# A change to a kernel

A Trainium2 kernel in Tile. Each change is traced through the code before it is run; then its result is given, and at the end why.

## The inputs

From the reference program:

~~~python
kernel_name = 'mk_recurrent_d4_jaxref_r8_984bf0'
~~~

The reference program's inputs, by name, type and shape:

~~~text
L0_attn_x: float32 [1, 2048, 128]
L0_attn_Wq: float32 [128, 128]
L0_attn_bq: float32 [128]
L0_attn_Wk: float32 [128, 128]
L0_attn_bk: float32 [128]
L0_attn_Wv: float32 [128, 128]
L0_attn_bv: float32 [128]
L0_attn_Wo: float32 [128, 128]
L0_attn_bo: float32 [128]
L0_ffn_weight: float32 [128, 128]
L0_ffn_aux_weight1: float32 [128, 128]
L0_ffn_aux_weight2: float32 [128, 128]
L0_ffn_bias: float32 [128]
L1_attn_Wq: float32 [128, 128]
L1_attn_bq: float32 [128]
L1_attn_Wk: float32 [128, 128]
L1_attn_bk: float32 [128]
L1_attn_Wv: float32 [128, 128]
L1_attn_bv: float32 [128]
L1_ffn_router_weight: float32 [32, 128]
L1_ffn_e_score_bias: float32 [32]
L1_ffn_gate_up_proj: float32 [32, 128, 128]
L1_ffn_down_proj: float32 [32, 128, 64]
L1_ffn_shared_gate_w: float32 [128, 128]
L1_ffn_shared_up_w: float32 [128, 128]
L1_ffn_shared_down_w: float32 [128, 128]
L2_attn_W_qkv: float32 [384, 128]
L2_attn_b_qkv: float32 [384]
L2_ffn_Wg: float32 [128, 24]
L2_ffn_W1: float32 [24, 128, 512]
L2_ffn_b1: float32 [24, 512]
L2_ffn_W2: float32 [24, 512, 128]
L2_ffn_b2: float32 [24, 128]
L2_ffn_ln_hid_w: float32 [4, 512]
L2_ffn_ln_hid_b: float32 [4, 512]
L2_ffn_ln_out_w: float32 [128]
L2_ffn_ln_out_b: float32 [128]
L3_attn_qw: float32 [128, 128]
L3_attn_kw: float32 [128, 128]
L3_attn_vw: float32 [128, 128]
L3_attn_ow: float32 [128, 128]
L3_ffn_Wr: float32 [128, 8]
L3_ffn_br: float32 [8]
L3_ffn_W1: float32 [8, 128, 512]
L3_ffn_b1: float32 [8, 512]
L3_ffn_W2: float32 [8, 512, 128]
L3_ffn_b2: float32 [8, 128]
~~~

## The kernel

This version passes the check below. Parts that the changes do not touch are left out, as marked.

~~~python
import math
from contextlib import ExitStack, contextmanager
from itertools import chain
import concourse.bass as bass
import concourse.tile as tile
from concourse import mybir
from concourse.masks import make_identity
from concourse._compat import with_exitstack
from concourse.two_stream_order import TwoStreamOrderEnforcer
F32 = mybir.dt.float32
FR = mybir.dt.float32r
BF16 = mybir.dt.bfloat16
F16 = mybir.dt.float16
I32 = mybir.dt.int32
U32 = mybir.dt.uint32
AF = mybir.ActivationFunctionType
ALU = mybir.AluOpType
AX = mybir.AxisListType
PSUM = bass.MemoryType.PSUM
DRAM = bass.MemoryType.DRAM
P = 128
T = 2048
NT = T // P
CH = 512
NCH = T // CH
TPC = CH // P
NH = 16
HD = 8
VW = HD + 1
SCALE = HD ** -0.5
EXP_RANGE = 70.0
LATER = 10**6
POOLMASK = 2
LOW1 = 2
GUBUFS = 4
STEP1 = 4.0
OLT = 2
W1BUFS = 5
W2BUFS = 5
HGBUFS = 4
XSBUFS = 12
PROBS3 = 8
KBUFS3 = 5
NHEADS3 = 1
V_RANGE = 1.0e4
BIG = 3.0e38
COLS = ("L0_attn_bq", "L0_attn_bk", "L1_attn_bq", "L1_attn_bk", "L2_bq", "L2_bk")
COLS2 = [f"{n}{c}_{f}" for n in "wb" for c in range(4) for f in range(4)]
ROWS = (("L0_attn_bv", P), ("L0_attn_bo", P), ("L0_ffn_bias", P), ("L1_attn_bv", P), ("L1_ffn_e_score_bias", 32),
        ("L2_bv", P), ("L2_ffn_ln_out_w", P), ("L2_ffn_ln_out_b", P), ("L3_ffn_br", 8))
W_L0 = ("L0_attn_Wk", "L0_attn_Wq", "L0_attn_Wv", "L0_attn_Wo", "L0_ffn_weightT", "L0_ffn_aux_weight1T", "L0_ffn_aux_weight2")
W_L1 = ("L1_attn_Wq", "L1_attn_Wk", "L1_attn_Wv")
class Net:
    def __init__(self, ctx, tc, io, out):
        self.tc, self.nc, self.io, self.out = tc, tc.nc, io, out
        self.ctx = ctx
        self.phase, self.phases = None, 0
        self.hdram = {}
        nc = self.nc
        pool = lambda name, bufs, **kw: ctx.enter_context(tc.tile_pool(name=name, bufs=bufs, **kw))
        self.const = pool("const", 1)
        self.state = pool("state", 1)
        self.small = pool("small", 2)
        self.dram = pool("dram", 1, space=DRAM)
        self.ps_m = pool("ps_m", 1, space=PSUM)
        self.banks({"s": 4})
        self.x = self.state.tile([P, NT, P], F32, name="x")
        self.ident = self.const.tile([P, P], F32, name="ident")
        make_identity(nc, self.ident)
        self.descend = self.const.tile([P, 24], F32, name="descend")
        nc.gpsimd.iota(self.descend, pattern=[[-1, 24]], base=24, channel_multiplier=0, allow_small_or_imprecise_dtypes=True)
    def load_constants(self):
        nc, io = self.nc, self.io
        cols = self.const.tile([P, len(COLS) + len(COLS2)], F32, name="cols")
        nc.sync.dma_start(cols, io["cols"])
        self.col = {n: cols[:, i : i + 1] for i, n in enumerate((*COLS, *COLS2))}
        total = sum(n for _, n in ROWS)
        rows = self.const.tile([P, total], F32, name="rows")
        nc.sync.dma_start(rows, io["rows"].partition_broadcast(P))
        self.row, at = {}, 0
        for n, w in ROWS:
            self.row[n] = rows[:, at : at + w]
            at += w
    @staticmethod
    def zip(*streams):
        at = [[0.0, i, s] for i, s in enumerate(streams)]
        while at:
            now = min(at)
            took = next(now[2], None)
            if took is None:
                at.remove(now)
            else:
                now[0] += took
    @contextmanager
    def later(self, offset):
        self.tc.cur_priority += offset
        yield
        self.tc.cur_priority -= offset
    def banks(self, tags):
        if self.phase:
            self.phase.close()
        self.phase = ExitStack()
        self.phases += 1
        self.ps_s = self.phase.enter_context(self.tc.tile_pool(name=f"ps_s{self.phases}", bufs=1, space=PSUM))
        self.ps_bufs = tags
    def psum_s(self, name, tag="s"):
        return self.ps_s.tile([P, CH], F32, tag=tag, name=name, bufs=self.ps_bufs[tag])
    def psum_m(self, name, tag="f"):
        if tag in self.ps_bufs:
            return self.psum_s(name, tag)
        return self.ps_m.tile([P, CH], F32, tag=tag, name=name, bufs=2 if tag == "f" else 1)
    def load(self, pool, name, shape, src):
        t = pool.tile(shape, F32, name=name)
        self.nc.sync.dma_start(t, src)
        return t
    def rsqrt(self, tag, out, v, n, eps):
        nc = self.nc
        a = self.small.tile([P, n], F32, tag=f"rs_a{tag}", name="rs_a")
        y = self.small.tile([P, n], I32, tag=f"rs_y{tag}", name="rs_y")
        t = self.small.tile([P, n], F32, tag=f"rs_t{tag}", name="rs_t")
        nc.vector.tensor_scalar_add(a, v, eps)
        nc.vector.tensor_scalar(y, a.bitcast(I32), 1, None, op0=ALU.logical_shift_right)
        nc.vector.tensor_scalar(y, y, -1.0, float(0x5F3759DF), op0=ALU.mult, op1=ALU.add)
        cur = y.bitcast(F32)
        for i in range(3):
            nc.vector.tensor_tensor(t, cur, cur, op=ALU.mult)
            nc.vector.scalar_tensor_tensor(t, t, -0.5, a, op0=ALU.mult, op1=ALU.mult)
            nc.vector.scalar_tensor_tensor(out if i == 2 else cur, t, 1.5, cur, op0=ALU.add, op1=ALU.mult)
    def layernorm(self, tag, dst, src, n, eps=1e-5):
        nc = self.nc
        st = self.small.tile([P, n, 6], F32, tag=f"ln_st{tag}", name="ln_st")
        mv = self.small.tile([P, n, 2], F32, tag=f"ln_mv{tag}", name="ln_mv")
        rs = self.small.tile([P, n], F32, tag=f"ln_rs{tag}", name="ln_rs")
        for i in range(n):
            nc.vector.bn_stats(st[:, i, :], src[:, i, :])
            nc.vector.bn_aggr(mv[:, i, :], st[:, i, :])
        self.rsqrt(tag, rs, mv[:, :, 1], n, eps)
        for i in range(n):
# ... lines 139 to 142 left out
    def norm_chunk(self, layer, c, pool, tag="f"):
# ... lines 144 to 148 left out
        for i in range(TPC):
            nc.tensor.transpose(pt[:, i * P : (i + 1) * P], xn[:, i, :], self.ident)
        nc.scalar.copy(xnT, pt)
        return xn, xnT
    def tokens_matmul(self, name, xnT, w, n=P, tag="f"):
        ps = self.psum_m(name, tag)
        for i in range(TPC):
            self.nc.tensor.matmul(ps[:, i * n : (i + 1) * n], xnT[:, i * P : (i + 1) * P], w, start=True, stop=True)
        return ps[:, : TPC * n].rearrange("p (t f) -> p t f", f=n)
    def gate(self, pool, name, arg, bufs=1):
        nc = self.nc
        u = pool.tile([P, TPC, P], F32, tag="gate", name=name, bufs=bufs)
        nc.scalar.activation(u, arg, AF.Tanh, scale=0.5)
# ... lines 162 to 167 left out
    def softmax_rows(self, wk, out, logits, n, tag):
# ... lines 169 to 171 left out
        nc.vector.tensor_tensor(out, logits, mx.unsqueeze(2).to_broadcast([P, TPC, n]), op=ALU.subtract)
        nc.scalar.activation(out, out, AF.Exp)
        nc.vector.tensor_reduce(mx, out, AX.X, ALU.add)
        nc.vector.reciprocal(mx, mx)
        nc.vector.tensor_tensor(out, out, mx.unsqueeze(2).to_broadcast([P, TPC, n]), op=ALU.mult)
    def first_max(self, wk, oh, vals, E, tag, c):
# ... lines 178 to 180 left out
        spread = lambda t: t.unsqueeze(2).to_broadcast([P, TPC, E])
        nc.vector.tensor_reduce(mx, vals, AX.X, ALU.max)
        nc.vector.tensor_tensor(eq, vals, spread(mx), op=ALU.is_equal)
        nc.vector.tensor_tensor(eq, eq, self.descend[:, 24 - E :].unsqueeze(1).to_broadcast([P, TPC, E]), op=ALU.mult)
# ... lines 185 to 189 left out
    def tri_mask(self, pool, name, below, above):
        m = pool.tile([P, P], F32, name=name)
        self.nc.gpsimd.memset(m, below)
        self.nc.gpsimd.affine_select(out=m, in_=m, pattern=[[-1, P]], compare_op=ALU.is_ge,
                                     fill=above, base=0, channel_multiplier=1)
        return m
    def heads_fill(self, layer):
        nc = self.nc
        self.hdram[layer] = [self.dram.tile([P, 4, T], F32, name=f"{n}d{layer}") for n in "kq"]
        with self.tc.tile_pool(name=f"fill{layer}", bufs=1) as pool:
# ... lines 200 to 202 left out
            for k, d in enumerate(self.hdram[layer]):
                nc.sync.dma_start(d[:, 3, :].rearrange("p (c n) -> p c n", n=CH),
                                  fill[:, 1 - k, :].unsqueeze(1).to_broadcast([P, NCH, CH]))
    def heads_init(self, ctx, layer, side, kbufs, probs, qbufs=2):
        nc, tc = self.nc, self.tc
        pool = lambda name, bufs: ctx.enter_context(tc.tile_pool(name=f"{name}{layer}", bufs=bufs, side=side))
        self.hp_w = pool("hwork", 1)
        self.hp = hp = pool("heads", 1)
        self.hp_p = pool("probs", probs)
        self.hname = layer
        self.kbufs = kbufs
        self.qbuf, self.qn = [], 0
        self.pending = None
        for _ in range(qbufs):
            self.add_q(hp)
        self.v = hp.tile([P, NCH, TPC * NH * VW + 32], F32, name=f"v{layer}")
        self.v5 = self.v[:, :, : TPC * NH * VW].rearrange("p c (t h w) -> p c t h w", h=NH, w=VW)
        self.norms = hp.tile([P, 3, NCH], F32, name=f"norms{layer}")
        self.head_sel = hp.tile([P, NH], BF16, name=f"head_sel{layer}")
        self.kd, self.qd = self.hdram[layer]
        self.od = [self.dram.tile([CH, CH], F32, name=f"od{layer}_{c}") for c in range(NCH)]
        sel = self.hp_w.tile([P, NH], F32, tag="sel", name=f"sel{layer}")
        nc.vector.tensor_reduce(sel, self.ident.rearrange("p (h d) -> p h d", d=HD), AX.X, ALU.add)
        nc.vector.tensor_copy(self.head_sel, sel)
        for c in range(NCH):
            nc.gpsimd.memset(self.v5[:, c, :, :, HD:], 1.0)
        nc.gpsimd.memset(self.v[:, :, TPC * NH * VW :], 0.0)
        nc.gpsimd.memset(self.norms, 0.0)
    def split(self, hi, lo, src, bias=None):
        nc = self.nc
        if bias is None:
# ... lines 234 to 238 left out
    def store_part(self, tp, c, k, kq, bias=None, bufs=1):
        nc = self.nc
        cs = slice(c * CH, (c + 1) * CH)
        pt = tp.tile([P, 2, CH], FR, tag="parts", name=f"parts{self.hname}_{c}_{k}")
# ... lines 243 to 247 left out
        else:
            nc.sync.dma_start(self.qd[:, 0:2, cs], pf[:, 0:1, :].to_broadcast([P, 2, CH]))
            nc.sync.dma_start(self.qd[:, 2, cs], pf[:, 1, :])
        sq = tp.tile([P, CH], BF16, tag="sq", name=f"sq{self.hname}_{c}_{k}", bufs=bufs)
        nc.gpsimd.tensor_tensor(sq, pf[:, 0, :], pf[:, 0, :], op=ALU.mult)
        return sq
    def store_norm(self, c, k, sq, tag="f"):
        nc = self.nc
        pn = self.psum_m(f"pnorm{self.hname}_{c}_{k}", tag)
        nc.tensor.matmul(pn[:NH, :], self.head_sel, sq, start=True, stop=True)
        nc.vector.tensor_reduce(self.norms[:NH, k, c : c + 1], pn[:NH], AX.X, ALU.max)
    def store_v(self, c, src, bias=None):
# ... lines 260 to 262 left out
        if bias is None:
            nc.vector.tensor_copy(dst, src)
        else:
            nc.vector.tensor_tensor(
                dst, src, bias.rearrange("p (h d) -> p h d", d=HD).unsqueeze(1).to_broadcast([P, TPC, NH, HD]), op=ALU.add)
        nc.vector.tensor_reduce(self.norms[:, 2, c : c + 1], dst, AX.XYZ, ALU.max, apply_absolute_value=True)
    def range_flag(self, scale):
# ... lines 270 to 275 left out
        nc.vector.tensor_scalar(b, b, 1.02 * (scale / EXP_RANGE) ** 2, None, op0=ALU.mult)
        nc.vector.scalar_tensor_tensor(b, top[:, 2:3], 1.0 / V_RANGE, b, op0=ALU.mult, op1=ALU.max)
        pb = self.psum_m("rf_ps")
        nc.tensor.transpose(pb[:1, :P], b, self.ident)
# ... lines 280 to 284 left out
    def load_k(self, name, g, c):
        k = self.hp.tile([P, CH], FR, tag="kaug", name=f"kaug{self.hname}_{name}_{g}_{c}", bufs=self.kbufs)
# ... lines 287 to 289 left out
    def add_q(self, pool):
        q = pool.tile([P, 4, CH], FR, name=f"qt{self.hname}_{len(self.qbuf)}")
        self.nc.gpsimd.memset(q.bitcast(F32), 0.0)
        self.qbuf.append(q)
# ... lines 294 to 303 left out
    def exact_shift(self, causal, kaug=None):
        nc = self.nc
        shift = self.qd.rearrange("(h d) r n -> d h r n", d=HD)
        with self.tc.tile_pool(name="shifts", bufs=2) as sp:
            if causal:
                mask = self.tri_mask(sp, "xs_mask", 0.0, -1.0e30)
            for g in range(4):
                ka = kaug[g] if kaug else [self.load_k("x", g, c) for c in range(NCH)]
                for c in range(NCH):
                    qt = self.next_q(c, g)
                    nk = c + 1 if causal else NCH
                    neg = sp.tile([P, TPC, 4], F32, tag="neg", name=f"neg{g}_{c}")
                    for i in range(TPC):
                        mx = sp.tile([P, 4, NCH], F32, tag="smx", name=f"smx{g}_{c}_{i}")
                        for j in range(4):
                            for kc in range(nk):
                                n = (i + 1) * P if causal and kc == c else CH
                                s = self.psum_m(f"sx{g}_{c}_{i}_{j}_{kc}")
                                nc.tensor.matmul(s, qt[:, j, i * P : (i + 1) * P], ka[kc],
# ... lines 323 to 325 left out
                                nc.vector.tensor_reduce(mx[:, j, kc : kc + 1], s[:, :n], AX.X, ALU.max)
                        nc.vector.tensor_reduce(neg[:, i, :], mx[:, :, :nk], AX.X, ALU.max, negate=True)
                    pt = self.psum_m(f"sxt{g}_{c}")
                    for i in range(TPC):
                        nc.tensor.transpose(pt[:4, i * P : (i + 1) * P], neg[:, i, :], self.ident)
                    hi = sp.tile([4, CH], FR, tag="shi", name=f"shi{g}_{c}")
                    lo = sp.tile([4, CH], FR, tag="slo", name=f"slo{g}_{c}")
                    self.split(hi, lo, pt[:4, :])
                    for k, part in enumerate((hi, lo)):
                        nc.sync.dma_start(shift[k][4 * g : 4 * g + 4, 3, c * CH : (c + 1) * CH], part.bitcast(F32))
    def heads_group(self, c, g, ka, qt, scale, causal):
        nc = self.nc
        nk = TPC * (c + 1) if causal else NT
        av = []
        def apply_v(kt, o, ps):
            if kt == 0:
                av.append(self.psum_m(f"av{self.hname}_{c}_{g}", tag="av"))
            for j in range(4):
                at = (kt % TPC * NH + 4 * g + j) * VW
                yield nc.tensor.matmul(av[0][32 * j : 32 * j + 32, o:], self.v[:, kt // TPC, at : at + 32], ps[j][:, o:],
                                       start=(kt == 0), stop=(kt == nk - 1), skip_group_check=True)
            if kt == nk - 1:
                ev = self.hp_w.tile([P, CH], F32, tag="ev", name=f"ev{self.hname}_{c}_{g}", bufs=2)
                nc.vector.tensor_copy(ev, av[0])
                nc.sync.dma_start(self.od[c][P * g : P * (g + 1), :], ev)
        for kt in range(nk):
            o = max(0, kt * P - c * CH) if causal else 0
            ps, scores = [], []
            for j in range(4):
                s = self.psum_s(f"s{self.hname}_{c}_{g}_{kt}_{j}", "s" if "s" in self.ps_bufs else "a")
                scores.append(nc.tensor.matmul(s[:, o:], ka[kt // TPC][:, kt % TPC * P : (kt % TPC + 1) * P], qt[:, j, o:],
                                               start=True, stop=True))
                p = self.hp_p.tile([P, CH], F32, tag="p", name=f"p{self.hname}_{c}_{g}_{kt}_{j}")
                nc.scalar.activation(p[:, o:], s[:, o:], AF.Exp, scale=scale)
                if causal and kt * P >= c * CH:
                    if c < POOLMASK:
                        nc.gpsimd.affine_select(out=p[:, o : o + P], in_=p[:, o : o + P], pattern=[[1, P]],
                                                compare_op=ALU.is_ge, fill=0.0, base=0, channel_multiplier=-1)
                    else:
                        nc.vector.copy_predicated(p[:, o : o + P], *self.mask3)
                ps.append(p)
            if self.pending:
                self.order.add_trailing(list(self.pending))
            else:
                self.order = TwoStreamOrderEnforcer(self.tc, min_lead=1)
            self.order.add_leading(scores)
            self.pending = apply_v(kt, o, ps)
            yield 2.0 * (CH - o) / CH
    def flush_heads(self):
        if self.pending:
            self.order.add_trailing(list(self.pending))
        self.pending = None
    def heads_output(self, c):
        nc = self.nc
        ol = self.hp_w.tile([P, 2, CH], F32, tag="ol", name=f"ol{self.hname}_{c}")
        src = self.od[c].rearrange("(h w) n -> h w n", w=32)
        nc.sync.dma_start(ol[:, 0, :], src[:, :HD, :])
        nc.sync.dma_start(ol[:, 1, :], src[:, HD : HD + 1, :].to_broadcast([NH, HD, CH]))
        for i in range(0, CH, P * OLT):
            a = slice(i, i + P * OLT)
            nc.vector.reciprocal(ol[:, 1, a], ol[:, 1, a])
            nc.vector.tensor_tensor(ol[:, 0, a], ol[:, 0, a], ol[:, 1, a], op=ALU.mult)
        return ol[:, 0, :]
    def open0(self, ctx):
        wp = ctx.enter_context(self.tc.tile_pool(name="w0", bufs=1))
        self.wp0 = wp
        wt = self.load(wp, "w0", [P, len(W_L0), P], self.io["w0"])
        self.w0 = {n: wt[:, i, :] for i, n in enumerate(W_L0)}
        self.heads_fill(0)
        self.heads_init(ctx, 0, None, 4 * NCH, 10)
    def start0(self):
        nc, w = self.nc, self.w0
        self.kaug0 = [[] for _ in range(4)]
        self.gd0 = []
        self.wf0 = self.ffn0_weight(self.wp0, w)
        with self.tc.tile_pool(name="parts0", bufs=2) as tp:
            squares = []
            for c in range(NCH):
                _, xnT = self.norm_chunk(0, c, tp)
                for k, n in enumerate("kq"):
                    kq = self.psum_m(f"kq0_{c}_{k}", "s" if c == 0 else "y")
                    nc.tensor.matmul(kq, w[f"L0_attn_W{n}"], xnT, start=True, stop=True)
                    squares.append((c, k, self.store_part(tp, c, k, kq, self.col[f"L0_attn_b{n}"], 2 * NCH)))
                for g in range(4):
                    self.kaug0[g].append(self.load_k("", g, c))
                self.store_v(c, self.tokens_matmul(f"pv{c}", xnT, w["L0_attn_Wv"]), self.row["L0_attn_bv"])
                z = self.tokens_matmul(f"pz{c}", xnT, self.wf0)
                a = tp.tile([P, TPC, P], F32, tag="ffn", name=f"ffn0_{c}")
                nc.vector.tensor_tensor(a, z, self.row["L0_ffn_bias"].unsqueeze(1).to_broadcast([P, TPC, P]), op=ALU.add)
                nc.scalar.activation(a, a, AF.Tanh)
                gd = self.dram.tile([P, TPC, P], F32, name=f"gd0_{c}")
                nc.sync.dma_start(gd, a)
                self.gd0.append(gd)
            for a in squares:
                self.store_norm(*a)
        flag = self.range_flag(SCALE)
        for g in range(4):
            self.zip(self.heads_group(0, g, self.kaug0[g], self.next_q(0, g), SCALE, False))
        self.flush_heads()
        self.q0 = self.next_q(1, 0)
        flag = nc.values_load(flag[0:1, 0:1], min_val=0, max_val=1)
        with self.tc.If(flag):
            self.exact_shift(False, self.kaug0)
            for g in range(4):
                self.zip(self.heads_group(0, g, self.kaug0[g], self.next_q(0, g), SCALE, False))
            self.flush_heads()
            self.load_q(self.q0, 1, 0)
            self.qn = self.qbuf.index(self.q0) + 1
    def heads0(self, c, g):
        qt = self.q0 if c == 1 and g == 0 else self.next_q(c, g)
        yield from self.heads_group(c, g, self.kaug0[g], qt, SCALE, False)
    def out0(self, c):
        nc, w = self.nc, self.w0
        po = self.tokens_matmul(f"po{c}", self.heads_output(c), w["L0_attn_Wo"], tag="y")
        s = self.hp_w.tile([P, TPC, P], F32, tag="s_tok", name=f"s_tok{c}")
        nc.vector.tensor_tensor(s, po, self.row["L0_attn_bo"].unsqueeze(1).to_broadcast([P, TPC, P]), op=ALU.add)
        a = self.hp_w.tile([P, TPC, P], F32, tag="ffn0", name=f"f0{c}")
        nc.sync.dma_start(a, self.gd0[c])
        self.gated_add(c, s, self.gate(self.hp_w, f"g0{c}", a))
    def ffn0_weight(self, wp, w):
        nc = self.nc
        pf = self.psum_m("pf")
        nc.tensor.matmul(pf[:, :P], w["L0_ffn_aux_weight1T"], w["L0_ffn_aux_weight2"], start=True, stop=True)
        a12 = wp.tile([P, P], F32, name="a12")
        nc.vector.tensor_copy(a12, pf[:, :P])
        pf2 = self.psum_m("pf2")
        nc.tensor.matmul(pf2[:, :P], w["L0_ffn_weightT"], a12, start=True, stop=True)
        wf = wp.tile([P, P], F32, name="wf")
        nc.vector.tensor_copy(wf, pf2[:, :P])
        return wf
    def open1(self, ctx):
        io = self.io
        sb = ctx.enter_context(self.tc.tile_pool(name="l1", bufs=1, side="right"))
# ... lines 459 to 466 left out
        self.later1 = sb.tile([P, NT], F32, name="later1")
        nc.gpsimd.iota(self.later1, pattern=[[-P, NT]], base=T - P, channel_multiplier=0, allow_small_or_imprecise_dtypes=True)
        self.cap1 = sb.tile([P, NT], F32, name="cap1")
        nc.gpsimd.memset(self.cap1, 0.0)
        nc.gpsimd.memset(self.cap1[:, NT - 1 :], BIG)
    def split1(self):
        nc = self.nc
        self.gu1 = []
        for e in range(17):
            raw = self.wk1.tile([P, TPC, P], F32, tag="th", name=f"gu_raw{e}")[:, :2, :]
            parts = self.wk1.tile([P, 2, 2, P], FR, tag="gu1", name=f"gu_parts{e}", bufs=GUBUFS)
            for i, t in enumerate(("gate", "up")):
                nc.sync.dma_start(raw[:, i, :], self.io[f"L1_{t}"][:, e, :])
            nc.gpsimd.tensor_copy(parts[:, :, 0, :], raw)
            nc.gpsimd.tensor_tensor(parts[:, :, 1, :], raw, parts[:, :, 0, :].bitcast(F32), op=ALU.subtract)
            self.gu1.append(self.dram.tile([P, 2, 2, P], F32, name=f"gu1_{e}"))
            nc.sync.dma_start(self.gu1[e], parts.bitcast(F32))
    def chunk1(self, c, ft, yt, ut=None):
        nc, wk, kT, mask = self.nc, self.wk1, self.kT1, self.mask1
        wr, w, wd = self.w1
        E, EP = 32, 16
        _, xnT = self.norm_chunk(1, c, wk, ft)
        x = [wk.tile([P, CH], FR, tag=t, name=f"x1{t}{c}", bufs=1) for t in ("xhi", "xlo")]
        nc.gpsimd.tensor_copy(x[0], xnT)
        nc.vector.tensor_tensor(x[1], xnT, x[0].bitcast(F32), op=ALU.subtract)
        def product(ps, w):
            for k, (i, j) in enumerate(((0, 0), (1, 0), (0, 1))):
                nc.tensor.matmul(ps, w[:, i, :], x[j], start=k == 0, stop=k == 2)
        comb = self.router1(c, wk, xnT, wr, ft)
        pc = self.psum_m(f"pc1{c}", ft)
        for i in range(TPC):
            nc.tensor.transpose(pc[:E, i * P : (i + 1) * P], comb[:, i, :], self.ident)
        cT = wk.tile([E, CH], F32, tag="cT", name=f"cT{c}", bufs=1)
        nc.vector.tensor_copy(cT, pc[:E, :])
        cd = self.dram.tile([EP, 2, CH], F32, tag="cd", name=f"cd{c}", bufs=2)
        nc.sync.dma_start(cd.rearrange("e b n -> (e b) n"), cT)
        qT = wk.tile([P, CH], F32, tag="q1T", name=f"q1T{c}", bufs=1)
        pq = self.psum_m(f"pq1{c}", ft)
        nc.tensor.matmul(pq, w[:, 0, :], xnT, start=True, stop=True)
        nc.scalar.activation(qT, pq, AF.Identity, bias=self.bq1, scale=1.0 / math.sqrt(P))
        pk = self.psum_m(f"pk1{c}", ft)
        nc.tensor.matmul(pk, w[:, 1, :], xnT, start=True, stop=True)
        nc.scalar.activation(kT[:, c * CH : (c + 1) * CH], pk, AF.Identity, bias=self.col["L1_attn_bk"])
        v = wk.tile([P, TPC, P], F32, tag="v1", name=f"v1{c}")
        nc.vector.tensor_tensor(v, self.tokens_matmul(f"pv1{c}", xnT, w[:, 2, :], tag=ft),
                                self.row["L1_attn_bv"].unsqueeze(1).to_broadcast([P, TPC, P]), op=ALU.add)
        py = self.psum_m(f"py1{c}", yt)
        for e in [EP] + list(range(EP)):
            if e < EP:
                cb = wk.tile([P, CH], F32, tag="cb", name=f"cb{c}_{e}", bufs=3)
                for k in range(2):
                    nc.sync.dma_start(cb[64 * k : 64 * k + 64], cd[e, k, :].partition_broadcast(64))
            gu = wk.tile([P, 2, 2, P], FR, tag="gu1", name=f"gu{c}_{e}", bufs=GUBUFS)
            nc.sync.dma_start(gu.bitcast(F32), self.gu1[e])
            pg = self.psum_m(f"pg1{c}_{e}", ft)
            product(pg, gu[:, 0])
            pu = self.psum_m(f"pu1{c}_{e}", ut or ft)
            product(pu, gu[:, 1])
            th = wk.tile([P, CH], F32, tag="th", name=f"th{c}_{e}")
            nc.scalar.activation(th, pg, AF.Tanh, scale=0.5)
# ... lines 527 to 537 left out
        for i in range(TPC):
            nc.tensor.transpose(pt[:, i * P : (i + 1) * P], yT[:, i * P : (i + 1) * P], self.ident)
# ... lines 540 to 542 left out
        nc.vector.tensor_tensor(v, v, ws.unsqueeze(2).to_broadcast([P, TPC, P]), op=ALU.mult)
        self.gated_add(c, v, self.gate(wk, f"g1{c}", y))
    def weight_sums(self, wk, c, qT, ft):
        nc = self.nc
        nb = c + 1
        nm = wk.tile([P, TPC, NCH], F32, tag="v_nm", name=f"v_nm{c}")
        l = wk.tile([P, TPC, NCH], F32, tag="v_l", name=f"v_l{c}")
        for k in range(TPC):
            for b in range(nb):
# ... lines 552 to 557 left out
                nc.scalar.activation(s[:, :n], s[:, :n], AF.Exp, bias=nm[:, k, b : b + 1], accum_out=l[:, k, b : b + 1])
# ... lines 559 to 563 left out
        e = wk.tile([P, TPC, NCH], F32, tag="v_e", name=f"v_e{c}")
        nc.vector.tensor_tensor(e[:, :, :nb], top.unsqueeze(2).to_broadcast([P, TPC, nb]), nm[:, :, :nb], op=ALU.subtract)
        nc.scalar.activation(e[:, :, :nb], e[:, :, :nb], AF.Exp)
# ... lines 567 to 569 left out
        if c == NCH - 1:
            nc.vector.tensor_scalar(top[:, TPC - 1 :], top[:, TPC - 1 :], 0.0, None, op0=ALU.min)
        nc.scalar.activation(top, top, AF.Exp)
# ... lines 573 to 577 left out
    def router1(self, c, wk, xnT, wr, ft):
# ... lines 579 to 588 left out
        nc.vector.tensor_tensor(cor[:, :, :E], rw, eb.unsqueeze(1).to_broadcast([P, TPC, E]), op=ALU.add)
# ... lines 590 to 601 left out
        nc.vector.tensor_tensor(rw, rw, ws.unsqueeze(2).to_broadcast([P, TPC, E]), op=ALU.mult)
        return rw
    def open_r2(self, ctx):
# ... lines 605 to 607 left out
        self.wk1 = ctx.enter_context(self.tc.tile_pool(name="l1w", bufs=2, side="right"))
        self.wkr = ctx.enter_context(self.tc.tile_pool(name="r2w", bufs=1, side="right"))
        sb = ctx.enter_context(self.tc.tile_pool(name="r2", bufs=1, side="right"))
# ... lines 611 to 617 left out
        nc.gpsimd.affine_select(out=self.before2, in_=self.before2, pattern=[[1, P]], compare_op=ALU.is_gt,
# ... lines 619 to 622 left out
        nc.gpsimd.iota(self.iota_c, pattern=[[1, C]], **iota)
        self.row_e = sb.tile([P, E], F32, name="row_e")
        nc.gpsimd.iota(self.row_e, pattern=[[P, E // 2], [P - C, 2]], **iota)
        self.tok2 = sb.tile([P, TPC], F32, name="tok2")
        nc.gpsimd.iota(self.tok2, pattern=[[P, TPC]], base=0, channel_multiplier=1, allow_small_or_imprecise_dtypes=True)
        self.upper2 = sb.tile([P, 1], F32, name="upper2")
        nc.gpsimd.memset(self.upper2, 1.0)
        nc.gpsimd.affine_select(out=self.upper2, in_=self.upper2, pattern=[[0, 1]], compare_op=ALU.is_ge,
# ... lines 631 to 634 left out
    def open2(self, ctx):
        nc, io = self.nc, self.io
        E, F = self.E2, self.F2
        pool = lambda name: ctx.enter_context(self.tc.tile_pool(name=name, bufs=1, side="left"))
# ... lines 639 to 641 left out
        for n, w in (("b1", F), ("b2", P)):
# ... lines 643 to 649 left out
            self.bp2.append(bp)
# ... lines 651 to 653 left out
    def route2(self, c, tag):
# ... lines 655 to 670 left out
        for i in range(TPC):
            if i < TPC - 1:
                n = TPC - 1 - i
                nc.tensor.matmul(loc[:, i + 1 :], self.ones2, ms[:, i : i + 1].to_broadcast([P, n, 2, E]),
                                 start=False, stop=False, skip_group_check=True)
            nc.tensor.matmul(loc[:, :, 1, :], self.ones2, ms[:, i : i + 1, 0, :].to_broadcast([P, TPC, E]),
# ... lines 677 to 685 left out
        kt = wk.tile([P, TPC, 2, E], F16, tag="kt2", name=f"kt2{c}")
        flat = lambda t: t.rearrange("p t k -> p (t k)")
        spread = lambda t: t.unsqueeze(3).to_broadcast([P, TPC, 2, E])
        nc.vector.tensor_tensor(oh, self.iota_c.unsqueeze(1).unsqueeze(1).to_broadcast([P, 2 * TPC, 2, C]),
                                flat(pos).unsqueeze(2).unsqueeze(3).to_broadcast([P, 2 * TPC, 2, C]), op=ALU.is_equal)
        nc.vector.tensor_tensor(kt, kept, spread(self.tok2.unsqueeze(2).to_broadcast([P, TPC, 2])), op=ALU.mult)
        for i in range(2 * TPC):
            nc.tensor.matmul(pi[: 2 * C, :E], oh[:, i].rearrange("p b n -> p (b n)"), kt[:, i // 2, i % 2, :],
# ... lines 694 to 701 left out
        slot = wk.tile([P, TPC, 2], F32, tag="slot2", name=f"slot2{c}")
        nc.vector.tensor_tensor(tmp, kept, gates.unsqueeze(2).to_broadcast([P, TPC, 2, E]), op=ALU.mult)
# ... lines 704 to 708 left out
        nc.vector.tensor_tensor(g, g, den.unsqueeze(2).to_broadcast([P, TPC, 2]), op=ALU.mult)
        nc.vector.tensor_tensor(tmp, kept, self.row_e.unsqueeze(1).unsqueeze(1).to_broadcast([P, TPC, 2, E]), op=ALU.mult)
        nc.vector.tensor_reduce(slot, tmp, AX.X, ALU.add)
        nc.vector.tensor_tensor(slot, slot, pos, op=ALU.add)
# ... lines 713 to 718 left out
        for i in range(TPC):
            nc.tensor.transpose(pcw[:E, i * P : (i + 1) * P], cw[:, i, :], self.ident)
# ... lines 721 to 729 left out
        nc.scalar.activation(qT, pq, AF.Identity, bias=self.bq2, scale=1.0 / math.sqrt(P))
# ... lines 731 to 733 left out
        nc.vector.tensor_tensor(v.rearrange("p (t f) -> p t f", f=P), self.tokens_matmul(f"pv2{c}", xnT, self.wqkv2[:, 2 * P :], tag=tag),
                                self.row["L2_bv"].unsqueeze(1).to_broadcast([P, TPC, P]), op=ALU.add)
# ... lines 736 to 741 left out
    def first2(self, c):
        nc, wk = self.nc, self.wk2
        E, C, F = self.E2, self.C2, self.F2
        EP, CC = E // 2, 2 * C
        xd, qkvd, cwd, g, sloti, invi = self.st2[c]
        xT = self.wk2a.tile([P, EP * CC], F32, tag="xslotT", name=f"xslotT{c}")
        for e0 in range(0, EP, 4):
            px = self.psum_m(f"px{c}_{e0}")
            for e in range(4):
                xs = self.wk2a.tile([CC, P], F32, tag="xs", name=f"xs{c}_{e0 + e}", bufs=XSBUFS)
                self.gather(xs, xd, invi[:CC, e0 + e : e0 + e + 1])
                nc.tensor.transpose(px[:, e * CC : (e + 1) * CC], xs, self.ident[:CC, :CC])
            nc.any.tensor_copy(xT[:, e0 * CC : (e0 + 4) * CC], px[:, : 4 * CC])
# ... lines 755 to 800 left out
    def expert2(self, c):
        nc, wk, io = self.nc, self.wk2, self.io
        EP, CC, F = self.E2 // 2, 2 * self.C2, self.F2
# ... lines 804 to 813 left out
        for e0 in range(0, EP, 4):
            py = self.psum_m(f"py2{c}_{e0}", "y")
            for e in range(e0, e0 + 4):
# ... lines 817 to 820 left out
                for f in range(TPC):
                    nc.tensor.transpose(pg[:, f * CC : (f + 1) * CC], hg[:, f * P : (f + 1) * P], self.ident[:CC, :CC])
                for f in range(TPC):
                    nc.scalar.activation(hT[:, f, :], pg[:, f * CC : (f + 1) * CC], AF.Relu,
                                         scale=self.col[f"w{c}_{f}"], bias=self.col[f"b{c}_{f}"])
                w2 = []
                for b in range(2):
                    w2.append(self.wk2b.tile([P, TPC, P], F32, tag="w2s", name=f"w2s{c}_{e}_{b}", bufs=W2BUFS))
# ... lines 829 to 840 left out
    def result2(self, c):
# ... lines 842 to 853 left out
        for n, op in (("w", ALU.mult), ("b", ALU.add)):
            nc.vector.tensor_tensor(y, y, self.row[f"L2_ffn_ln_out_{n}"].unsqueeze(1).to_broadcast([P, TPC, P]), op=op)
        self.y2[c] = y
        yield 8
    def attend2(self, c):
# ... lines 859 to 864 left out
        out = wk.tile([P, TPC, P], F32, tag="s2", name=f"s2_{c}", bufs=NCH)
        nb = c + 1
        for k in range(TPC):
            mx = wk.tile([P, NCH], F32, tag="w_mx", name=f"w_mx{c}_{k}", bufs=2)
            lp = wk.tile([P, NCH], F32, tag="w_lp", name=f"w_lp{c}_{k}", bufs=2)
            blocks = []
            for b in range(nb):
                n = (k + 1) * P if b == c else CH
                s = self.psum_s(f"ws{c}_{k}_{b}", "a")
# ... lines 874 to 878 left out
                blocks.append((sc, n))
# ... lines 880 to 882 left out
            for b, (sc, n) in enumerate(blocks):
                nc.scalar.activation(sc[:, :n], sc[:, :n], AF.Exp, bias=top, accum_out=lp[:, b : b + 1])
                pt = self.psum_s(f"w_pt{c}_{k}_{b}", "a")
                for j in range(0, n, P):
                    nc.tensor.transpose(pt[:, j : j + P], sc[:, j : j + P], self.ident)
# ... lines 888 to 897 left out
    def open3(self, ctx):
        nc, io = self.nc, self.io
        pool = lambda name: ctx.enter_context(self.tc.tile_pool(name=name, bufs=1, side="right"))
# ... lines 901 to 908 left out
        nc.gpsimd.affine_select(out=later, in_=later, pattern=[[-1, P]], compare_op=ALU.is_gt,
# ... lines 910 to 912 left out
        self.mask3 = (later, zero)
        self.heads_init(ctx, 3, "right", KBUFS3, PROBS3, 1)
# ... lines 915 to 921 left out
        nc.gpsimd.affine_select(out=self.tri3, in_=self.tri3, pattern=[[1, P]], compare_op=ALU.is_gt,
# ... lines 923 to 926 left out
        nc.gpsimd.iota(self.iota3, pattern=[[1, P]], **iota)
        self.tok3 = sb.tile([P, NT], F32, name="tok3")
        nc.gpsimd.iota(self.tok3, pattern=[[P, NT]], base=0, channel_multiplier=1, allow_small_or_imprecise_dtypes=True)
        self.y3 = {}
    def close3(self, ctx):
        self.wk3b = ctx.enter_context(self.tc.tile_pool(name="l3b", bufs=1, side="left"))
        self.add_q(self.wk3b)
    def prepare3(self, c, tag):
# ... lines 935 to 940 left out
        cb = self.cos3[:, c * TPC : (c + 1) * TPC, :].unsqueeze(2).to_broadcast(shape)
        sn = self.sin3[:, c * TPC : (c + 1) * TPC, :].unsqueeze(2).to_broadcast(shape)
        for k in (0, 1):
# ... lines 944 to 959 left out
            for i in range(TPC):
                nc.tensor.transpose(kq[:, i * P : (i + 1) * P], rot[:, i, :], self.ident)
# ... lines 962 to 965 left out
        nc.vector.tensor_tensor(lg, self.tokens_matmul(f"pl3{c}", xnT, self.wr3, E, tag),
                                self.row["L3_ffn_br"].unsqueeze(1).to_broadcast([P, TPC, E]), op=ALU.add)
        probs = wk.tile([P, TPC, E], F32, tag="probs3", name=f"probs3{c}")
# ... lines 969 to 971 left out
    def sort3(self, c0, c1):
# ... lines 973 to 1009 left out
        nc.vector.tensor_scalar(begin, begin, float(P), None, op0=ALU.mult)
        pos = wk.tile([P, n, E], F32, tag="pos3", name=f"pos3{name}")
        nc.vector.tensor_tensor(pos, cnt[:, :n, :], pr0, op=ALU.add)
        nc.vector.tensor_tensor(pos, pos, begin.unsqueeze(1).to_broadcast([P, n, E]), op=ALU.add)
        nc.vector.tensor_tensor(pos, pos, oh, op=ALU.mult)
        slot = wk.tile([P, n], F32, tag="slot3", name=f"slot3{name}")
# ... lines 1016 to 1025 left out
        nc.vector.tensor_tensor(ge, iota_s[:1].unsqueeze(2).to_broadcast([1, ns, E]),
                                end[:1].unsqueeze(1).to_broadcast([1, ns, E]), op=ALU.is_ge)
        es = wk.tile([1, ns], F32, tag="es3", name=f"es3{name}")
        nc.vector.tensor_reduce(es, ge, AX.X, ALU.add)
        esi = sb.tile([1, ns], I32, name=f"esi3{name}")
        nc.vector.tensor_scalar(esi, es, float(E - 1), None, op0=ALU.min)
        pi = self.psum_m(f"pi3{name}", "y")
        for t in range(n):
            rh = wk.tile([P, P], F16, tag="rh3", name=f"rh3{name}_{t}", bufs=2)
            tv = wk.tile([P, ns], F16, tag="tv3", name=f"tv3{name}_{t}", bufs=2)
            nc.vector.tensor_scalar(rh, self.iota3, row[:, t : t + 1], None, op0=ALU.is_equal)
            nc.vector.tensor_scalar(tv, iota_s, tf[:, t : t + 1], self.tok3[:, t : t + 1], op0=ALU.is_equal, op1=ALU.mult)
            nc.tensor.matmul(pi[:, :ns], rh, tv, start=(t == 0), stop=(t == n - 1))
        inv = sb.tile([P, ns], U32, name=f"inv3{name}")
        nc.vector.tensor_copy(inv, pi[:, :ns])
        yd = self.dram.tile([ns * P, P], F32, name=f"yd3{name}")
        for c in range(c0, c1):
            self.y3[c] = yd, slu[:, (c - c0) * TPC : (c - c0 + 1) * TPC]
        self.tiles3 = [(name, s, esi, inv, self.xd3, yd) for s in range(ns)]
    def ffn3(self, took):
        for a in self.tiles3:
            self.slots3(*a)
            yield took / len(self.tiles3)
    def slots3(self, name, s, esi, inv, xd, yd):
        nc, wk, io = self.nc, self.wk3b, self.io
        E, F = 8, 512
        e = nc.values_load(esi[0:1, s : s + 1], engines=[mybir.EngineType.Pool], min_val=0, max_val=E - 1)
        w = wk.tile([P, 2 * F + TPC + P], F32, tag="w3", name=f"w3{name}_{s}", bufs=2)
        nc.gpsimd.dma_start(w, io["L3_W"][bass.ds(e, 1)].rearrange("e p f -> (e p) f"))
        xs = wk.tile([P, P], F32, tag="xs3", name=f"xs3{name}_{s}", bufs=2)
        self.gather(xs, xd, inv[:, s : s + 1])
        px = self.psum_m(f"px3{name}_{s}")
        nc.tensor.transpose(px[:, :P], xs, self.ident)
        xT = wk.tile([P, P], F32, tag="xT3", name=f"xT3{name}_{s}", bufs=2)
        nc.vector.tensor_copy(xT, px[:, :P])
        ph = self.psum_m(f"ph3{name}_{s}")
        for f in range(TPC):
            nc.tensor.matmul(ph[:, f * P : (f + 1) * P], w[:, f * P : (f + 1) * P], xT, start=True, stop=True)
        h = wk.tile([P, TPC, P], F32, tag="h3", name=f"h3{name}_{s}", bufs=2)
        for f in range(TPC):
            nc.vector.tensor_scalar(h[:, f, :], ph[:, f * P : (f + 1) * P], w[:, 2 * F + f : 2 * F + f + 1], 0.0,
                                    op0=ALU.add, op1=ALU.max)
        py = self.psum_m(f"py3{name}_{s}")
        for f in range(TPC):
            nc.tensor.matmul(py[:, :P], h[:, f, :], w[:, F + f * P : F + (f + 1) * P], start=(f == 0), stop=(f == TPC - 1))
        ys = wk.tile([P, P], F32, tag="ys3", name=f"ys3{name}_{s}", bufs=2)
        nc.vector.tensor_tensor(ys, py[:, :P], w[:, 2 * F + TPC :], op=ALU.add)
        nc.sync.dma_start(yd[s * P : (s + 1) * P, :], ys)
    def heads3(self, c):
        for g in range(4):
            ka = [self.load_k(c, g, b) for b in range(c + 1)]
            yield from self.heads_group(c, g, ka, self.next_q(c, g), SCALE, True)
    def silu3(self, c):
        nc, wk = self.nc, self.wk3b
        y = wk.tile([P, TPC, P], F32, tag="y3", name=f"y3{c}", bufs=2)
        yd, slu = self.y3[c]
        for t in range(TPC):
            self.gather(y[:, t, :], yd, slu[:, t : t + 1])
        nc.vector.tensor_tensor(y, y, self.gate3[:, c * TPC : (c + 1) * TPC].unsqueeze(2).to_broadcast([P, TPC, P]), op=ALU.mult)
        return self.gate(wk, f"g3{c}", y, NCH)
    def out3(self, c, gate):
        self.gated_add(c, self.tokens_matmul(f"po3{c}", self.heads_output(c), self.wo3), gate)
    def early3(self):
        gate = self.silu3(NCH - 1)
        yield 3
        for c in range(NCH - 1):
            self.out3(c, self.silu3(c))
            yield 3
        self.last3 = gate
    def general3(self, flag):
        nc = self.nc
        flag = nc.values_load(flag[0:1, 0:1], min_val=0, max_val=1)
        with self.tc.If(flag):
            self.exact_shift(True)
            for c in range(NCH):
                nc.sync.dma_start(self.xc(c), self.x3d[c * CH : (c + 1) * CH, :].rearrange("(t p) f -> p t f", p=P))
                self.zip(self.heads3(c))
                self.flush_heads()
                self.out3(c, self.silu3(c))
    def run(self, layers=(0, 1, 2, 3)):
        nc = self.nc
        xv = self.io["x"].rearrange("(t p) c -> p t c", p=P)
        for c in range(NCH):
            nc.sync.dma_start(self.xc(c), xv[:, c * TPC : (c + 1) * TPC, :])
        self.load_constants()
        ctx = [ExitStack() for _ in range(4)]
        low = lambda: self.later(LATER)
        if 0 in layers:
            self.open0(ctx[0])
# ... lines 1115 to 1118 left out
        if 1 in layers or 2 in layers:
            with low():
                self.open_r2(ctx[1])
                if 1 in layers:
                    self.open1(ctx[1])
# ... lines 1124 to 1129 left out
        for c in range(1, NCH):
            heads = chain(*(self.heads0(c, g) for g in range(4) if 0 in layers))
# ... lines 1132 to 1134 left out
            self.zip(heads, chain(chunk1(c - 1, "f", "y"), route2(c - 1, "f")))
        if 0 in layers:
            self.flush_heads()
            self.out0(NCH - 1)
        ctx[0].close()
        self.banks({"g": 2, "a": 2})
        if 2 in layers:
            self.open2(ctx[2])
        self.zip(chunk1(NCH - 1, "g", "y", "a"))
        if 2 in layers:
            with low():
                s2 = [self.attend2(c) for c in range(NCH - 1)]
            self.zip(self.first2(0))
            self.zip(self.hidden2(0), self.first2(1))
        for c in range(NCH + 1):
            if 2 in layers:
                parts = [(self.result2, c - 1), (self.expert2, c), (self.hidden2, c + 1), (self.first2, c + 2)]
                self.zip(*[f(k) for f, k in parts if 0 <= k < NCH])
                if c:
                    self.gated_add(c - 1, s2[c - 1], self.gate(self.wk2b, f"g2{c - 1}", self.y2[c - 1]))
            if c == 0:
                self.zip(route2(NCH - 1, "f"))
                ctx[1].close()
                if 3 in layers:
                    self.open3(ctx[3])
                if 2 in layers:
                    with low():
                        s2.append(self.attend2(NCH - 1))
            if 3 in layers and 0 < c < NCH:
                with low():
                    self.prepare3(c - 1, "f")
                    if c - 1 < NHEADS3:
                        self.zip(self.heads3(c - 1))
                        self.flush_heads()
        ctx[2].close()
        self.banks({"s": 4})
        if 3 in layers:
            self.close3(ctx[3])
            self.prepare3(NCH - 1, "f")
            for c in range(NHEADS3, NCH - 1):
                self.zip(self.heads3(c))
            self.sort3(0, NCH)
            flag = self.range_flag(SCALE)
            self.zip(self.heads3(NCH - 1), chain(self.ffn3(50), self.early3()))
            self.flush_heads()
            self.out3(NCH - 1, self.last3)
            self.general3(flag)
            ctx[3].close()
        self.phase.close()
        ov = self.out.rearrange("(t p) c -> p t c", p=P)
        for c in range(NCH):
            nc.sync.dma_start(ov[:, c * TPC : (c + 1) * TPC, :], self.xc(c))
@with_exitstack
def tile_net(ctx: ExitStack, tc: tile.TileContext, io, out, layers=(0, 1, 2, 3)):
    Net(ctx, tc, io, out).run(layers)
def host_layout(inputs):
    import numpy as np
    a = {k: np.asarray(v) for k, v in inputs.items()}
    a["L0_ffn_weightT"] = a["L0_ffn_weight"].T
    a["L0_ffn_aux_weight1T"] = a["L0_ffn_aux_weight1"].T
    a["L2_bq"], a["L2_bk"], a["L2_bv"] = np.split(a["L2_attn_b_qkv"], 3)
    io = {"x": a["L0_attn_x"].reshape(T, P)}
    for n in "wb":
        for c in range(4):
            for f in range(4):
                a[f"{n}{c}_{f}"] = a[f"L2_ffn_ln_hid_{n}"][c, f * P : (f + 1) * P]
    io["cols"] = np.stack([a[n] for n in (*COLS, *COLS2)], axis=1)
    io["rows"] = np.concatenate([a[n] for n, _ in ROWS])
    io["w0"] = np.stack([a[n] for n in W_L0], axis=1)
    io["w1"] = np.stack([a[n] for n in W_L1], axis=1)
    io["L1_ffn_router_weightT"] = a["L1_ffn_router_weight"].T
    gu = a["L1_ffn_gate_up_proj"].reshape(16, 2, 2, 64, P)
# ... lines 1207 to 1241 left out
~~~

## The check

Each version is built for the chip and then run in the instruction-level simulator with its race detector on. The run must end, and the outputs must be finite and agree with the reference within bounds. A version can fail by a data race, a semaphore race, a deadlock, NaN or inf, wrong values, a read of memory that it has not written, or a refusal by the build. The simulator fills memory that was never written with NaN and refuses most reads of bytes that still belong to an earlier tile. Tile gives a tile its slot at its first write; tiles of one tag take their slots in the order in which the code first writes them, while other ready work may be reordered; a deadlock over slots is found when the kernel is built. The race detector takes semaphore waits and drains, with what follows from them, as order. Queue order serves between TensorE's matmuls and transposes, except in the row-tile case below; on another engine it does not order a compute instruction's write after an earlier compute instruction's read, whatever the distance. It also counts as data races, when nothing orders them, two engines on one PSUM bank and 32-partition quadrant, reads included; two matmuls from different row tiles of one tiling mode into one bank and quadrant; and two Pool instructions in which different Q7 cores both read or both write the same 16 partitions, the cores being counted from each operand's start partition. A wait on an engine's compute instruction covers its earlier compute instructions. Most reads of SBUF or PSUM bytes last written under another tensor's name are refused, padding included.

## Change 1, to the kernel above

~~~diff
--- before.py
+++ after.py
@@ -39,7 +39,8 @@
 W2BUFS = 5
 HGBUFS = 4
 XSBUFS = 12
-PROBS3 = 8
+PROBS0 = 5
+PROBS3 = 4
 KBUFS3 = 5
 NHEADS3 = 1
 V_RANGE = 1.0e4
@@ -63,7 +64,7 @@
         self.small = pool("small", 2)
         self.dram = pool("dram", 1, space=DRAM)
         self.ps_m = pool("ps_m", 1, space=PSUM)
-        self.banks({"s": 4})
+        self.banks({"s": 2})
         self.x = self.state.tile([P, NT, P], F32, name="x")
         self.ident = self.const.tile([P, P], F32, name="ident")
         make_identity(nc, self.ident)
@@ -105,9 +106,11 @@
         self.ps_bufs = tags
     def psum_s(self, name, tag="s"):
         return self.ps_s.tile([P, CH], F32, tag=tag, name=name, bufs=self.ps_bufs[tag])
+    def psum_pair(self, name):
+        return self.ps_s.tile([P, 2, CH], F32, tag="s", name=name, bufs=self.ps_bufs["s"])
     def psum_m(self, name, tag="f"):
         if tag in self.ps_bufs:
-            return self.psum_s(name, tag)
+            return self.psum_pair(name)[:, 0, :] if tag == "s" else self.psum_s(name, tag)
         return self.ps_m.tile([P, CH], F32, tag=tag, name=name, bufs=2 if tag == "f" else 1)
     def load(self, pool, name, shape, src):
         t = pool.tile(shape, F32, name=name)
@@ -351,19 +354,23 @@
         for kt in range(nk):
             o = max(0, kt * P - c * CH) if causal else 0
             ps, scores = [], []
-            for j in range(4):
-                s = self.psum_s(f"s{self.hname}_{c}_{g}_{kt}_{j}", "s" if "s" in self.ps_bufs else "a")
-                scores.append(nc.tensor.matmul(s[:, o:], ka[kt // TPC][:, kt % TPC * P : (kt % TPC + 1) * P], qt[:, j, o:],
-                                               start=True, stop=True))
-                p = self.hp_p.tile([P, CH], F32, tag="p", name=f"p{self.hname}_{c}_{g}_{kt}_{j}")
-                nc.scalar.activation(p[:, o:], s[:, o:], AF.Exp, scale=scale)
+            m = 2 if "s" in self.ps_bufs else 1
+            for j0 in range(0, 4, m):
+                name = f"{self.hname}_{c}_{g}_{kt}_{j0}"
+                s = self.psum_pair("s" + name) if m == 2 else self.psum_s("s" + name, "a").unsqueeze(1)
+                p = self.hp_p.tile([P, 2, CH], F32, tag="p", name="p" + name)[:, :m, :]
+                for j in range(j0, j0 + m):
+                    scores.append(nc.tensor.matmul(s[:, j - j0, o:], ka[kt // TPC][:, kt % TPC * P : (kt % TPC + 1) * P],
+                                                   qt[:, j, o:], start=True, stop=True))
+                nc.scalar.activation(p[:, :, o:], s[:, :, o:], AF.Exp, scale=scale)
                 if causal and kt * P >= c * CH:
+                    a = p[:, :, o : o + P]
                     if c < POOLMASK:
-                        nc.gpsimd.affine_select(out=p[:, o : o + P], in_=p[:, o : o + P], pattern=[[1, P]],
+                        nc.gpsimd.affine_select(out=a, in_=a, pattern=[[0, m], [1, P]],
                                                 compare_op=ALU.is_ge, fill=0.0, base=0, channel_multiplier=-1)
                     else:
-                        nc.vector.copy_predicated(p[:, o : o + P], *self.mask3)
-                ps.append(p)
+                        nc.vector.copy_predicated(a, *(t.unsqueeze(1).to_broadcast([P, m, P]) for t in self.mask3))
+                ps += [p[:, j, :] for j in range(m)]
             if self.pending:
                 self.order.add_trailing(list(self.pending))
             else:
@@ -392,7 +399,7 @@
         wt = self.load(wp, "w0", [P, len(W_L0), P], self.io["w0"])
         self.w0 = {n: wt[:, i, :] for i, n in enumerate(W_L0)}
         self.heads_fill(0)
-        self.heads_init(ctx, 0, None, 4 * NCH, 10)
+        self.heads_init(ctx, 0, None, 4 * NCH, PROBS0)
     def start0(self):
         nc, w = self.nc, self.w0
         self.kaug0 = [[] for _ in range(4)]
@@ -1167,7 +1174,7 @@
                         self.zip(self.heads3(c - 1))
                         self.flush_heads()
         ctx[2].close()
-        self.banks({"s": 4})
+        self.banks({"s": 2})
         if 3 in layers:
             self.close3(ctx[3])
             self.prepare3(NCH - 1, "f")
~~~

### Trace

1. The hunks.
- Constants: `PROBS0 = 5` is new; `PROBS3` goes from 8 to 4. Both set `bufs` of the "probs" pool.
- `__init__`: `banks({"s": 2})`, two slots of tag "s".
- `psum_pair` is new: a `[P, 2, CH]` fp32 tile of tag "s". `psum_m(..., "s")` returns its first half.
- `heads_group`: `m` heads share one `s` tile and one `p` tile; `p` is always allocated `[P, 2, CH]`; one Exp, one mask instruction for each group of `m` heads.
- `open0`: layer 0 gets 5 probs slots instead of 10.
- `run`: the last phase gets `banks({"s": 2})`.

2. PSUM space. A pair is 2 × 512 × 4 = 4096 bytes a partition, two banks. Two slots take four banks, as four single tiles did. `ps_m` holds "f" (2), "y" (1), "av" (1): eight in all, as before. The phase `{"g": 2, "a": 2}` is untouched.

3. Matmul outputs. `s[:, j - j0, o:]` starts at byte (j − j0) × 2048 + 4·o and ends at the end of that 2 KiB half, so each output stays in one bank. The Trainium skill, "PSUM — Partial Sum Buffer", states that a first matmul clears the written-bits of the bank holding its output only. Both matmuls have `start=True, stop=True`, and neither touches the other's bank. In `start0`, `kq` for c = 0 is bank 0 of a pair, `[P, CH]`, fully written by its matmul; the second bank is never read. Two `kq` tiles at c = 0 fit two slots.

4. Exp over two banks. `s[:, :, o:]` is `[128, 2, 512 − o]` with a step of one bank. The Trainium skill, "Advanced Engine Details and Errata", says trn2 can read several banks in one instruction. Both halves are written over `o:` by the inner `for j` loop before the activation. For causal c = 1, kt = 5, o = 128: columns 128..511 of both halves are written and read, and `apply_v` reads `ps[j][:, o:]` with the same o. No unwritten byte is read.

5. Mask. `pattern=[[0, m], [1, P]]` matches `a` of shape `[P, m, P]`; step 0 over the head index repeats the triangle. Input and output are the same partitions 0..127, in SBUF. For c ≥ 2 `copy_predicated` writes the strided `a` and reads mask and zero broadcast to `[P, 2, P]`; a step of 0 appears on sources only, and the shapes agree. The creation of `later` and `zero` is partly left out.

6. SBUF space. A `p` slot is 4096 bytes. Layer 0: 5 × 4096 = 20480, against 10 × 2048 = 20480. Layer 3: 4 × 4096 = 16384, against 8 × 2048 = 16384. No growth.

7. Slots with m = 2. Each kt takes two `p` tiles. `apply_v(kt)` is a generator and is traced only at `list(self.pending)` in trip kt + 1, after the scores and Exps of kt + 1. So kt and kt + 1 may both hold slots: four tiles. Layer 0 has 5 slots; layer 3 has 4. With two "s" slots, the scores of kt + 1 wait for the Exps of kt, which wait for `p` slots freed by `apply_v(kt − 2)` at four slots; those matmuls lie earlier. The chain runs backwards only, and these phases close.

8. Is there a call with m = 1? In `run`, after `self.banks({"g": 2, "a": 2})`: `if c - 1 < NHEADS3: self.zip(self.heads3(c - 1))`. With `NHEADS3 = 1` and c = 1, `heads3(0)` runs in the phase without "s", so `m = 1`. `open3` made the pool with `PROBS3` = 4. Here `p = self.hp_p.tile([P, 2, CH], ...)[:, :m, :]` takes a whole slot for one head. Each kt takes four tiles, and the pool holds four, where the passing code had eight slots for four tiles a trip.

9. The loop by hand, c = 0, g = 0, nk = 4, "a" with two slots.
- kt = 0: tiles p(0,0..3) fill all four slots. `pending` is None, so `TwoStreamOrderEnforcer(self.tc, min_lead=1)` is made and `add_leading(scores)` takes four matmuls as one entry.
- kt = 1: S(1,0) and S(1,1) get the two "a" slots once the Exps of kt = 0 have read theirs. Exp(1,0) first-writes p(1,0) and needs a free slot. A slot is freed when p(0,0) has been read by matmul j = 0 of `apply_v(0)`.
- S(1,2) needs an "a" slot, freed only when Exp(1,0) has read s(1,0).
- After the j0 loop, `add_trailing(list(self.pending))` registers the four matmuls of `apply_v(0)`, then `add_leading(scores)` registers S(1,0..3).

10. Does `apply_v(0)` have to follow S(1,2)? The enforcer's source is not among the printed lines and the Trainium skill does not say. The printed use gives this much: one leading entry and one trailing entry a trip, a lead of one. Two readings remain. If the leading entry of kt + 1 must go ahead of the trailing entry of kt, the cycle is S(1,2) → "a" slot → Exp(1,0) → `p` slot → `apply_v(0)` j = 0 → S(1,3) → S(1,2). If the lead is met by entry kt alone, `apply_v(0)` is free once Exp and mask of kt = 0 finish, frees the slots, and the loop proceeds one trip at a time.

11. Which reading the code supports. The deferral through `self.pending` exists to put the scores of kt + 1 ahead of `apply_v(kt)` on TensorE; data dependence already puts `apply_v(kt)` after the scores of kt, so an enforcer with `min_lead=1` adds something only if it holds the trailing entry behind the next scores. The constants agree: `PROBS3 = 8` is exactly two trips of four tiles, and 10 exceeds it. A lead counted in single instructions relaxes the edge; then j = 0 frees p(0,0), Exp(1,0) runs, S(1,2) runs, and no cycle forms. The call order also counts against a hard edge, since `add_trailing` precedes `add_leading` of the same trip. The cycle is therefore likely but depends on the lead being taken per list.

12. Remaining places. No explicit semaphore is added or removed. With m = 1, `unsqueeze(1)` gives `[P, 1, CH]`, and the unwritten second half of `p` is not read, since `ps` holds `range(m)` only. `ps` keeps four entries in head order. `general3` runs under "s" with m = 2.

13. Weighing. Shapes, banks, space and values hold in the m = 2 phases. The one regression in the printed lines is `heads3(0)` under the "a" phase: two trips need eight `p` tiles and the pool has four, with two score slots behind them. With the scores of kt = 1 ordered ahead of `apply_v(0)`, S(1,2) can never get a bank, and the build should report a deadlock over slots before any simulation. A pass follows if the ordering leaves `apply_v(0)` free. The forecast is a deadlock.

Verdict before the run: it deadlocks (chance of passing: 36 in 100).

### Result

The version deadlocked.

~~~text
DeadlockException: Deadlock detected!
Tile s3_0_0_1_2_14335 (needed by I-14337, InstMatmult from kernel.py::363) is waiting for a slot of tag 'a' of pool 'ps_s2' (bufs=2); all of that tag's slots are held by s3_0_0_1_0_14325, s3_0_0_1_1_14330.
Tile p3_0_0_1_0_14326 (needed by I-14328, InstActivation from kernel.py::365) is waiting for a slot of tag 'p' of pool 'probs3' (bufs=4); all of that tag's slots are held by p3_0_0_0_0_14306, p3_0_0_0_1_14311, p3_0_0_0_2_14316, p3_0_0_0_3_14321.
Tile kaug3_1_0_1_16132 (needed by I-16133, InstDMACopy from kernel.py::291) is waiting for a slot of tag 'kaug' of pool 'heads3' (bufs=5); all of that tag's slots are held by kaug3_0_0_0_14299, kaug3_0_1_0_14398, kaug3_0_2_0_14504, kaug3_0_3_0_14610, kaug3_1_0_0_16130.
If the tiles on a line above must be live at the same time, raise bufs= for their tag or give some of them another tag.
  line 1245, in kernel: with tile.TileContext(nc, schedule_with_timeline_sim=True) as tc:
~~~

## Trying a fix

Steps 8 to 10 found it: with m = 1 the four whole-slot tiles p3_0_0_0_0 to _3 fill PROBS3 = 4, and p3_0_0_1_0 blocks behind them. Score s3_0_0_1_2 then waits on tag 'a'; kaug3_1_0_1 only queues behind. One p pair must serve two heads in both phases.

~~~diff
--- before.py
+++ after.py
@@ -356,20 +356,21 @@
             ps, scores = [], []
             m = 2 if "s" in self.ps_bufs else 1
-            for j0 in range(0, 4, m):
-                name = f"{self.hname}_{c}_{g}_{kt}_{j0}"
-                s = self.psum_pair("s" + name) if m == 2 else self.psum_s("s" + name, "a").unsqueeze(1)
-                p = self.hp_p.tile([P, 2, CH], F32, tag="p", name="p" + name)[:, :m, :]
-                for j in range(j0, j0 + m):
-                    scores.append(nc.tensor.matmul(s[:, j - j0, o:], ka[kt // TPC][:, kt % TPC * P : (kt % TPC + 1) * P],
-                                                   qt[:, j, o:], start=True, stop=True))
-                nc.scalar.activation(p[:, :, o:], s[:, :, o:], AF.Exp, scale=scale)
+            for j0 in range(0, 4, 2):
+                p = self.hp_p.tile([P, 2, CH], F32, tag="p", name=f"p{self.hname}_{c}_{g}_{kt}_{j0}")
+                for j1 in range(j0, j0 + 2, m):
+                    name = f"s{self.hname}_{c}_{g}_{kt}_{j1}"
+                    s = self.psum_pair(name) if m == 2 else self.psum_s(name, "a").unsqueeze(1)
+                    for j in range(j1, j1 + m):
+                        scores.append(nc.tensor.matmul(s[:, j - j1, o:], ka[kt // TPC][:, kt % TPC * P : (kt % TPC + 1) * P],
+                                                       qt[:, j, o:], start=True, stop=True))
+                    nc.scalar.activation(p[:, j1 - j0 : j1 - j0 + m, o:], s[:, :, o:], AF.Exp, scale=scale)
                 if causal and kt * P >= c * CH:
                     a = p[:, :, o : o + P]
                     if c < POOLMASK:
-                        nc.gpsimd.affine_select(out=a, in_=a, pattern=[[0, m], [1, P]],
+                        nc.gpsimd.affine_select(out=a, in_=a, pattern=[[0, 2], [1, P]],
                                                 compare_op=ALU.is_ge, fill=0.0, base=0, channel_multiplier=-1)
                     else:
-                        nc.vector.copy_predicated(a, *(t.unsqueeze(1).to_broadcast([P, m, P]) for t in self.mask3))
-                ps += [p[:, j, :] for j in range(m)]
+                        nc.vector.copy_predicated(a, *(t.unsqueeze(1).to_broadcast([P, 2, P]) for t in self.mask3))
+                ps += [p[:, j, :] for j in range(2)]
             if self.pending:
                 self.order.add_trailing(list(self.pending))
~~~

Every trip now takes two p slots in either phase, so four slots hold trips kt and kt + 1. Exp(1,0) gets a slot before apply_v(0) runs, which frees the 'a' slot for S(1,2). SBUF and PSUM totals stay the same. The two Exps of a pair write disjoint halves before one mask. What remains is that the two-bank Exp and three-dimensional masks have yet to be simulated. Chance of passing: 85 in 100.

The patched version passed the check.

The pass confirms that two slots a trip clear the deadlock, and that the two-bank Exps and paired masks satisfy the check; the patched version was not run on a chip. The patch cures the fault. In `heads3(0)` there is still one Exp for each `s` tile, as in the change, but a pair now shares one `p` slot and one mask, which waits for both Exps. The try says that one p pair must serve two heads in both phases; that is one cure. `NHEADS3 = 0` would instead move that call to the "s" phase, giving up its early start. No hunk was tested alone.

## Why change 1 failed

The rule comes from the code and the message: while `apply_v(kt)` waits for the scores of kt + 1, tag 'p' must hold the tiles of trip kt and those that the Exps of kt + 1 must write to free score slots for the rest of that trip. With `m = 1` and two 'a' slots that is four tiles and the first two of the next trip, six in all, and the pool had four. The edge that holds `apply_v(0)` back likely comes from `TwoStreamOrderEnforcer(self.tc, min_lead=1)`, whose source is not printed. The enforcer and the two 'a' slots were there before the change; what protected these lines was eight slots for four tiles a trip.

On a chip. The build stops while the instructions are being ordered, so no program exists and nothing reaches a chip.

The trace in hindsight. Steps 8 and 9 decided it: `m = 1` under the "a" phase, with four tiles a trip in four slots. Steps 10 and 11 rested on the unprinted enforcer and a guess at its purpose. The result settles that doubt in part: `apply_v(0)` freed no slot, so the readings that leave its first matmul free do not hold; the exact edge stays unnamed. Step 5 rested partly on left-out lines. The patched version passed with the two-bank Exp and broadcast masks of steps 3 to 5 and with the four slots for `m = 2` of step 7, so these hold for the check. No second fault showed.

To carry over. When a change packs several heads into one larger tile and cuts `bufs` to match, check every call site and PSUM phase for a fallback that still takes one tile a head, and recount the slots against the tiles that a deferred consumer keeps live, together with those of the next trip that must be written before that consumer may run.
